# Earlier attention start: split input loads, the pad fill of the first scratch moved between queues, context weight splits folded into the batch loop, and a deeper row ring

A Trainium2 kernel in raw Bass, reviewed for correctness before it was run.

## The reference

~~~python
import numpy as np
import jax
import jax.numpy as jnp
def _softmax(x, axis=-1):
    return jax.nn.softmax(x, axis=axis)
def _gelu(x):
    return jax.nn.gelu(x, approximate=True)
def _silu(x):
    return jax.nn.silu(x)
def _sigmoid(x):
    return jax.nn.sigmoid(x)
def _layernorm(x, axis=-1, eps=1e-05):
    m = jnp.mean(x, axis=axis, keepdims=True)
    v = jnp.var(x, axis=axis, keepdims=True)
    return (x - m) / jnp.sqrt(v + eps)
def _scatter_add(tgt, idx, src, axis=0):
    return tgt.at[idx].add(src)
def _segment_sum(src, seg, n):
    return jax.ops.segment_sum(src, seg, n)
kernel_name = 'mk_decoder_postln_d1_seqx_r8_3b9038'
def setup_inputs(seed: int=0):
    np.random.seed(seed)
    _w = jnp.asarray
    def _rec_inputs():
        import jax
        import jax.numpy as jnp
        _rk = jax.random.key(seed)
        x = -0.000125 + 0.9999 * jax.random.normal(jax.random.fold_in(_rk, 1), (4, 256, 256), jnp.float32)
        _lenS = 256 - jax.random.randint(jax.random.fold_in(_rk, 7), (4,), 0, max(1, 256 // 4) + 1, jnp.int32)
        _lenS2 = 256 - jax.random.randint(jax.random.fold_in(_rk, 8), (4,), 0, max(1, 256 // 4) + 1, jnp.int32)
        itok_BxS_13_99985 = jax.random.randint(jax.random.fold_in(_rk, 11), (4, 256), 13, 99986, jnp.int32)
        _ctx_2048P = jax.random.normal(jax.random.fold_in(_rk, 12), (4, 16, 256), jnp.float32)
        _ctx_2048c = jax.random.dirichlet(jax.random.fold_in(_rk, 512), 0.3 * jnp.ones((16,), jnp.float32), (4, 256))
        _ctx_2048t = jnp.einsum('bsk,bkd->bsd', _ctx_2048c, _ctx_2048P)
        _ctx_2048t = _ctx_2048t * jax.lax.rsqrt(jnp.mean(jnp.square(_ctx_2048t)) + 1e-12) * 0.953939
        ctx_2048 = 6.82029e-06 + 0.0200006 * (_ctx_2048t + 0.3 * jax.random.normal(jax.random.fold_in(_rk, 612), (4, 256, 256), jnp.float32))
        return (x, itok_BxS_13_99985, ctx_2048)
    x, itok_BxS_13_99985, ctx_2048 = _rec_inputs()
    def _L0_attn_setup():
        import jax, jax.numpy as jnp
        import numpy as np
        HIDDEN = 256
        NUM_HEADS = 16
        HEAD_DIM = HIDDEN // NUM_HEADS
        RANK = 64
        BATCH = 1
        SEQ = 256
        key = jax.random.key(seed)
        k1, k2, k3, k4, k5 = jax.random.split(key, 5)
        s_in = 0.02
        return {'hidden_states': jax.random.normal(k1, (BATCH, SEQ, HIDDEN), jnp.float32), 'Wq': jax.random.normal(k2, (RANK, HIDDEN), jnp.float32) * s_in, 'Wk': jax.random.normal(k3, (RANK, HIDDEN), jnp.float32) * s_in, 'Wv': jax.random.normal(k4, (HIDDEN, HIDDEN), jnp.float32) * s_in, 'Wo': jax.random.normal(k5, (HIDDEN, HIDDEN), jnp.float32) * s_in}
    _L0_attn_all = _L0_attn_setup()
    _L0_attn_in = {k: v for k, v in _L0_attn_all.items() if k in ('Wq', 'Wk', 'Wv', 'Wo')}
    del _L0_attn_all
    def _L0_xattn_setup():
        import jax, jax.numpy as jnp
        import numpy as np
        B, S, D = (4, 512, 256)
        E = 4
        F = 1024 // E
        VOCAB = 12500
        key = jax.random.key(seed)
        k1, k2, k3, k4, k5 = jax.random.split(key, 5)
        hidden_states = jax.random.normal(k1, (B, S, D), dtype=jnp.float32)
        token_ids = jax.random.randint(k2, (B, S), 0, VOCAB, dtype=jnp.int64)
        Wg = jax.random.normal(k3, (E, F, D), dtype=jnp.float32) * 0.02
        Wu = jax.random.normal(k4, (E, F, D), dtype=jnp.float32) * 0.02
        Wd = jax.random.normal(k5, (E, D, F), dtype=jnp.float32) * 0.02
        return {'hidden_states': hidden_states, 'token_ids': token_ids, 'Wg': Wg, 'Wu': Wu, 'Wd': Wd}
    _L0_xattn_all = _L0_xattn_setup()
    _L0_xattn_in = {k: v for k, v in _L0_xattn_all.items() if k in ()}
    del _L0_xattn_all
    def _L0_ffn_setup():
        import jax, jax.numpy as jnp
        import numpy as np
        D_MODEL = 256
        D_FF = 1024
        N_EXPERTS = 4
        B, S = (2, 256)
        key = jax.random.key(seed)
        ks = jax.random.split(key, 6)
        scale = 0.02
        return {'hidden_states': jax.random.normal(ks[0], (B, S, D_MODEL), dtype=jnp.float32), 'Wr': jax.random.normal(ks[1], (D_MODEL, N_EXPERTS), dtype=jnp.float32) * scale, 'br': jnp.zeros((N_EXPERTS,), dtype=jnp.float32), 'Wg': jax.random.normal(ks[2], (N_EXPERTS, D_MODEL, D_FF), dtype=jnp.float32) * scale, 'Wu': jax.random.normal(ks[3], (N_EXPERTS, D_MODEL, D_FF), dtype=jnp.float32) * scale, 'Wd': jax.random.normal(ks[4], (N_EXPERTS, D_FF, D_MODEL), dtype=jnp.float32) * scale}
    _L0_ffn_all = _L0_ffn_setup()
    _L0_ffn_in = {k: v for k, v in _L0_ffn_all.items() if k in ('Wr', 'br', 'Wg', 'Wu', 'Wd')}
    del _L0_ffn_all
    return {'x': x, 'itok_BxS_13_99985': itok_BxS_13_99985, 'ctx_2048': ctx_2048, 'L0_attn_Wq': _L0_attn_in['Wq'], 'L0_attn_Wk': _L0_attn_in['Wk'], 'L0_attn_Wv': _L0_attn_in['Wv'], 'L0_attn_Wo': _L0_attn_in['Wo'], 'L0_ffn_Wr': _L0_ffn_in['Wr'], 'L0_ffn_br': _L0_ffn_in['br'], 'L0_ffn_Wg': _L0_ffn_in['Wg'], 'L0_ffn_Wu': _L0_ffn_in['Wu'], 'L0_ffn_Wd': _L0_ffn_in['Wd']}
def reference(x, itok_BxS_13_99985, ctx_2048, L0_attn_Wq, L0_attn_Wk, L0_attn_Wv, L0_attn_Wo, L0_ffn_Wr, L0_ffn_br, L0_ffn_Wg, L0_ffn_Wu, L0_ffn_Wd):
    import jax
    import jax.numpy as jnp
    def _L0_attn_ref(hidden_states, Wq, Wk, Wv, Wo):
        import jax, jax.numpy as jnp
        import numpy as np
        HIDDEN = 256
        NUM_HEADS = 16
        HEAD_DIM = HIDDEN // NUM_HEADS
        RANK = 64
        BATCH = 1
        SEQ = 256
        b, s, _ = hidden_states.shape
        qf = hidden_states @ Wq.T
        kf = hidden_states @ Wk.T
        head_f = jnp.ones((NUM_HEADS, RANK), hidden_states.dtype)
        scores = jnp.einsum('hr,bir,bjr->bhij', head_f, qf, kf)
        attn = jax.nn.softmax(scores.astype(jnp.float32), axis=-1).astype(hidden_states.dtype)
        v = (hidden_states @ Wv.T).reshape(b, s, NUM_HEADS, HEAD_DIM).transpose(0, 2, 1, 3)
        out = jnp.einsum('bhij,bhjd->bhid', attn, v)
        out = out.transpose(0, 2, 1, 3).reshape(b, s, HIDDEN)
        return out @ Wo.T
    def _L0_xattn_ref(hidden_states, token_ids, Wg, Wu, Wd):
        import jax, jax.numpy as jnp
        import numpy as np
        B, S, D = (4, 512, 256)
        E = 4
        F = 1024 // E
        VOCAB = 12500
        tokens_per_expert = VOCAB // E
        tid = jnp.clip(token_ids, 0, VOCAB - 1)
        expert_ids = jnp.minimum(tid // tokens_per_expert, E - 1)
        out = jnp.zeros_like(hidden_states)
        for e in range(E):
            g = jax.nn.silu(jnp.einsum('bsd,fd->bsf', hidden_states, Wg[e]))
            u = jnp.einsum('bsd,fd->bsf', hidden_states, Wu[e])
            y = jnp.einsum('bsf,df->bsd', g * u, Wd[e])
            out = jnp.where((expert_ids == e)[..., None], y, out)
        return out
    def _L0_ffn_ref(hidden_states, Wr, br, Wg, Wu, Wd):
        import jax, jax.numpy as jnp
        import numpy as np
        D_MODEL = 256
        D_FF = 1024
        N_EXPERTS = 4
        B, S = (2, 256)
        b, s, d = hidden_states.shape
        x = hidden_states.reshape(-1, d)
        logits = x @ Wr + br
        probs = jax.nn.softmax(logits, axis=-1)
        top_w, top_idx = jax.lax.top_k(probs, 1)
        g = jnp.einsum('td,edf->tef', x, Wg)
        u = jnp.einsum('td,edf->tef', x, Wu)
        h = jax.nn.silu(g) * u
        y = jnp.einsum('tef,efd->ted', h, Wd)
        sel = jnp.take_along_axis(y, top_idx[:, :, None], axis=1)[:, 0]
        out = sel * top_w
        return out.reshape(b, s, d)
    x = _layernorm(x + _L0_attn_ref(x, L0_attn_Wq, L0_attn_Wk, L0_attn_Wv, L0_attn_Wo), axis=-1)
    x = _layernorm(x + _L0_xattn_ref(x, itok_BxS_13_99985, ctx_2048, ctx_2048, ctx_2048), axis=-1)
    x = _layernorm(x + _L0_ffn_ref(x, L0_ffn_Wr, L0_ffn_br, L0_ffn_Wg, L0_ffn_Wu, L0_ffn_Wd), axis=-1)
    return x
_drawn_inputs = setup_inputs
def setup_inputs(seed=0):
    import zlib
    import numpy as np
    out = dict(_drawn_inputs(seed))
    spreads = {'L0_ffn_br': (0.0, 0.8)}
    factors = {'L0_attn_Wq': 6.098,
     'L0_attn_Wk': 5.497,
     'L0_attn_Wv': 4.701,
     'L0_attn_Wo': 4.74,
     'L0_ffn_Wr': 5.688,
     'L0_ffn_Wg': 4.804,
     'L0_ffn_Wu': 4.728,
     'L0_ffn_Wd': 4.749}
    for name, (base, spread) in spreads.items():
        noise = np.random.default_rng([zlib.crc32(name.encode()), seed]).standard_normal(out[name].shape)
        drawn = base * np.exp(spread * noise) if base else spread * noise
        out[name] = jnp.asarray(drawn.astype(out[name].dtype))
    for name, factor in factors.items():
        out[name] = (out[name] * factor).astype(out[name].dtype)
    return out
~~~

## The kernel before

This version passed the check below.

Parts that the change does not touch are left out, as marked.

~~~python
from contextlib import ExitStack
import numpy as np
import concourse.bass as bass
from concourse import mybir
ALU = mybir.AluOpType
ACT = mybir.ActivationFunctionType
AX = mybir.AxisListType
F32 = mybir.dt.float32
F32R = mybir.dt.float32r
BF16 = mybir.dt.bfloat16
I32 = mybir.dt.int32
P = 128
D = 256
DK = D // P
BATCH, SEQ = 4, 256
TOKENS = BATCH * SEQ
CHUNKS = TOKENS // P
RANK = 64
E = 4
VOCAB = 12500
PER_EXPERT = VOCAB // E
F = 1024
NQ = 4
FQ = F // NQ
T = (TOKENS + E * (P - 1)) // P
EPS = 1e-5
FAR = float(1 << 20)
TOK, LOG, ROW = D, D + 1, 264
REGION = TOKENS
BLOCKS2 = (E - 1) * (REGION // P) + T
RING = 4
PIECE = 512
GU = DK * 2 * FQ
CHUNK = GU + (FQ // P) * D
SLOTS = 3
CTX_CHUNK = (E // 2) * DK * D
N_CTX = 2
def route_kernel(nc, aw, xT_in, x_in, ids_in, wr_in, br_in, ctx_in, wffn_in, out):
    scr1 = nc.dram_tensor("x1_sorted", (T * P, ROW), F32).ap()
    scr2 = nc.dram_tensor("x2_sorted", (BLOCKS2 * P, ROW), F32).ap()
    with ExitStack() as ctx:
        def sb(name, shape, dt=F32):
            return ctx.enter_context(nc.sbuf_tensor(name, shape, dt))
        def sem(name):
            return ctx.enter_context(nc.semaphore(name))
        w_hi = sb("w_hi", [P, 2 * E * CHUNK], F32R)
        w_lo = sb("w_lo", [P, 2 * E * CHUNK], F32R)
        xr = sb("xr", [P, T * 2 * D], F32R)
        hT = sb("hT", [P, 2, 2, FQ], F32R)
        stage = sb("stage", [P, SLOTS, CHUNK])
        arena = sb("arena", [P, 9984])
        rows = sb("rows", [P, T, ROW])
        ring = sb("ring", [P, RING, ROW])
        gate = sb("gate", [P, 2, FQ])
        hid = sb("hid", [P, 2, FQ])
        x2T = sb("x2T", [P, D])
        padrow = sb("padrow", [P, ROW])
        ident = sb("ident", [P, P])
        below = sb("below", [P, P], BF16)
        ones = sb("ones", [P, P], BF16)
        ids = sb("ids", [P, CHUNKS], I32)
        wr = sb("wr", [P, DK, E])
        br = sb("br", [1, E])
# ... lines 64 to 110 left out
        def carve(n):
            cut[0] += n
            return arena[:, cut[0] - n:cut[0]]
        xT = carve(DK * TOKENS).rearrange("p (k n) -> p k n", k=DK)
        xn = carve(CHUNKS * D).rearrange("p (c d) -> p c d", c=CHUNKS)
        awt = carve(DK * (2 * RANK + 2 * D))
        wqk = awt[:, 0:DK * 2 * RANK].rearrange("p (k n) -> p k n", k=DK)
        wv = awt[:, 256:256 + DK * D].rearrange("p (k n) -> p k n", k=DK)
        woT = awt[:, 768:768 + DK * D].rearrange("p (k n) -> p k n", k=DK)
        wvo = carve(DK * D).rearrange("p (k n) -> p k n", k=DK)
        zt = carve(2 * 2 * D).rearrange("p (b c d) -> p b c d", b=2, c=2)
        at = carve(2 * 2 * SEQ).rearrange("p (b i j) -> p b i j", b=2, i=2)
        aT = carve(2 * 2 * SEQ).rearrange("p (b j i) -> p b j i", b=2, j=2)
        qk = carve(2 * 2 * SEQ).rearrange("p (b w i) -> p b w i", b=2, w=2)[0:RANK]
        acc = arena[:, 0:T * D].rearrange("p (t d) -> p t d", t=T)
        ctx_hi, ctx_lo = xr[:, 0:E * DK * D], xr[:, E * DK * D:2 * E * DK * D]
# ... lines 127 to 133 left out
        bank = [ctx.enter_context(nc.psum_tensor(f"bank{i}", [P, 512], F32)) for i in range(8)]
        pQK, pZ, pS, pT, pO, pR1, pW = bank[0], bank[1], bank[2:4], bank[4], bank[5], bank[6], bank[7]
        pX, pG, pH, pY, pC, pL, pR = bank[0], bank[1], bank[2], bank[3], bank[4], bank[5], bank[6]
        fX = [bank[0], bank[7]]
        fA, fH, fY = [bank[1], bank[5]], [bank[2], bank[6]], [bank[3], bank[4]]
        d_aw, d_xT, d_x, d_ids, d_wr = (sem(n) for n in ("d_aw", "d_xT", "d_x", "d_ids", "d_wr"))
        d_init1, d_init2 = sem("d_init1"), sem("d_init2")
        d_chunk = [sem(f"d_chunk{i}") for i in range(SLOTS)]
        d_rows = [sem(f"d_rows{t}") for t in range(T)]
        d_scat = [sem(f"d_scat{i}") for i in range(RING)]
        consts = sem("consts")
        pad_ready = sem("pad_ready")
        wvo_done, wvo_copied = sem("wvo_done"), sem("wvo_copied")
        m1_ready, r1_done, route1 = sem("m1_ready"), sem("r1_done"), sem("route1")
        qk_done, z_done, s_done, t_done, o_done = (sem(n) for n in ("qk_done", "z_done", "s_done", "t_done", "o_done"))
        qk_copied, z_copied, exp_done, aT_copied = (sem(n) for n in ("qk_copied", "z_copied", "exp_done", "aT_copied"))
        negmax_ready, o_read = sem("negmax_ready"), sem("o_read")
        var_ready, rstd_ready, row_ready = sem("var_ready"), sem("rstd_ready"), sem("row_ready")
# ... lines 152 to 163 left out
        def scat(n):
            return d_scat[n % RING], 16 * (n // RING + 1)
        def pieces(n):
            return CTX_CHUNK // PIECE if n < N_CTX else CHUNK // PIECE
# ... lines 168 to 171 left out
        def piece_list(n):
            got = []
            for i in range(pieces(n)):
                src = stage[:, n % SLOTS, i * PIECE:(i + 1) * PIECE]
                if n < N_CTX:
                    o = n * CTX_CHUNK + i * PIECE
                    got.append((src, ctx_hi[:, o:o + PIECE], ctx_lo[:, o:o + PIECE]))
                else:
                    q, e = divmod(n - N_CTX, E)
                    o = ((q % 2) * E + e) * CHUNK + i * PIECE
                    got.append((src, w_hi[:, o:o + PIECE], w_lo[:, o:o + PIECE]))
            return got
        all_pieces = [(n, i) + p for n in range(N_CTX + NQ * E) for i, p in enumerate(piece_list(n))]
        CTX_PIECES = pieces_to(N_CTX)
        Q_PIECES = E * pieces(N_CTX)
        share = [0, 0, 1, 2, 1, 2, 1, 2, 1, 2, 0]
        assert sum(share) == Q_PIECES and len(share) == T
        def quarter_pieces(q, t):
            a = CTX_PIECES + q * Q_PIECES + sum(share[:t])
            return range(a, a + share[t])
        items = [(q, t) for q in range(NQ) for t in range(T)]
        block = ctx.enter_context(nc.Block())
        @block.sync
        def _(sp):
            sp.dma_start(awt, aw).then_inc(d_aw, 16)
            sp.dma_start(ids[:], ids_in).then_inc(d_ids, 16)
            sp.dma_start(xT, xT_in.rearrange("p (k n) -> p k n", k=DK)).then_inc(d_xT, 16)
            sp.dma_start(xn, x_in.rearrange("p (c d) -> p c d", c=CHUNKS)).then_inc(d_x, 16)
            def load_chunk(n):
                if n >= SLOTS:
                    sp.wait_ge(split_lo, pieces_to(n - SLOTS + 1))
                src = ctx_in[:, n * CTX_CHUNK:(n + 1) * CTX_CHUNK] if n < N_CTX else wffn_in[n - N_CTX]
                sp.dma_start(stage[:, n % SLOTS, 0:pieces(n) * PIECE], src).then_inc(d_chunk[n % SLOTS], 16)
            for n in range(N_CTX + 2):
                load_chunk(n)
            sp.dma_start(wr[:], wr_in.rearrange("p (k n) -> p k n", k=DK)).then_inc(d_wr, 16)
            sp.dma_start(br[:], br_in).then_inc(d_wr, 16)
            sp.wait_ge(pad_ready, 1)
            sp.dma_start(scr2.rearrange("(p r) c -> p r c", p=P),
                         padrow[:].unsqueeze(1).broadcast_to([P, BLOCKS2, ROW])).then_inc(d_init2, 16)
            load_chunk(N_CTX + 2)
            for n in range(CHUNKS):
                sp.wait_ge(*scat(n))
            for t in range(T):
                sp.dma_start(rows[:, t, :], scr1[t * P:(t + 1) * P, :]).then_inc(d_rows[t], 16)
            load_chunk(N_CTX + 3)
            for n in range(N_CTX + 4, N_CTX + 7):
                load_chunk(n)
            for n in range(CHUNKS, CHUNKS + T):
                sp.wait_ge(*scat(n))
            sp.wait_ge(tables, 2)
            for t in range(T):
                r = sp.value_load(row2[0:1, t:t + 1], min_val=0, max_val=(BLOCKS2 - 1) * P)
                sp.dma_start(rows[:, t, :], scr2[bass.ds(r, P), :]).then_inc(d_rows[t], 16)
            for n in range(N_CTX + 7, N_CTX + NQ * E):
                load_chunk(n)
            for n in range(CHUNKS + T, CHUNKS + 2 * T):
                sp.wait_ge(*scat(n))
        @block.gpsimd
        def _(pool):
            def const(ins):
                ins.then_inc(consts, 1)
                const.n += 1
            const.n = 0
            g = nc.gpsimd
            const(g.memset(padrow[:], 0.0))
            const(g.memset(ident[:], 1.0))
            const(g.memset(below[:], 1.0))
# ... lines 240 to 242 left out
            const(g.iota(tok[:], pattern=[[P, CHUNKS]], base=0, channel_multiplier=1,
                         allow_small_or_imprecise_dtypes=True))
            const(g.iota(tile_no[:], pattern=[[1, T]], base=0, channel_multiplier=0,
                         allow_small_or_imprecise_dtypes=True))
            const(g.iota(fill[:], pattern=[[0, E], [P, CHUNKS]], base=0, channel_multiplier=0,
                         allow_small_or_imprecise_dtypes=True))
            const(g.iota(prio[:], pattern=[[-1, E]], base=E, channel_multiplier=0,
                         allow_small_or_imprecise_dtypes=True))
            const(g.iota(base2[:], pattern=[[REGION, E]], base=0, channel_multiplier=0,
                         allow_small_or_imprecise_dtypes=True))
            pool.wait_ge(consts, const.n)
            g.memset(padrow[:, TOK:TOK + 1], FAR).then_inc(pad_ready, 1)
            const(g.affine_select(out=ident[:], in_=ident[:], compare_op=ALU.is_equal, fill=0.0, base=0,
                                  pattern=[[-1, P]], channel_multiplier=1))
            const(g.affine_select(out=below[:], in_=below[:], compare_op=ALU.is_gt, fill=0.0, base=0,
                                  pattern=[[1, P]], channel_multiplier=-1))
            def split(k):
                _, _, src, hi, lo = all_pieces[k]
                pool.wait_ge(split_hi, k + 1)
                g.tensor_tensor(out=lo, in0=src, in1=hi.bitcast(F32), op=ALU.subtract).then_inc(split_lo, 1)
            def root(n, buf, width):
                pool.wait_ge(var_ready, n + 1)
                g.tensor_tensor(out=rstd[:, buf, 0:width], in0=mv[:, buf, 0:width, 1], in1=mhalf[:, 0:width],
                                op=ALU.pow).then_inc(rstd_ready, 1)
            for k in range(CTX_PIECES):
                split(k)
            pool.wait_ge(route1, 1)
            pool.wait_ge(d_init1, 16)
            done = CTX_PIECES
            for b in range(BATCH):
                root(LN1 + b, b % 2, 2)
                for i in range(2):
                    c = 2 * b + i
                    pool.wait_ge(row_ready, c + 1)
                    g.indirect_dma_start(out=scr1, out_offset=bass.IndirectOffsetOnAxis(ap=slot1[:, c:c + 1], axis=0),
                                         in_=ring[:, c % RING, :], in_offset=None, bounds_check=T * P - 1,
                                         oob_is_err=False).then_inc(d_scat[c % RING], 16)
                split(done)
                done += 1
            pool.wait_ge(d_init2, 16)
            for i in range(T + 4):
                if 1 <= i <= T:
                    root(LN2 + i - 1, (i - 1) % 2, 1)
                if 4 <= i:
                    t = i - 4
                    n = CHUNKS + t
                    pool.wait_ge(slot_ready, t + 1)
                    g.indirect_dma_start(out=scr2, out_offset=bass.IndirectOffsetOnAxis(ap=slot2[:, t:t + 1], axis=0),
                                         in_=ring[:, n % RING, :], in_offset=None, bounds_check=E * REGION - 1,
                                         oob_is_err=False).then_inc(d_scat[n % RING], 16)
                if done < CTX_PIECES + Q_PIECES:
                    split(done)
                    done += 1
            assert done == CTX_PIECES + Q_PIECES
            for q in range(NQ):
                for t in range(T):
                    if q < NQ - 1:
                        for k in quarter_pieces(q + 1, t):
                            split(k)
            for t in range(T):
                n = CHUNKS + T + t
                root(LN3 + t, t % 2, 1)
                pool.wait_ge(out_ready, t + 1)
                g.indirect_dma_start(out=out, out_offset=bass.IndirectOffsetOnAxis(ap=outidx[:, t:t + 1], axis=0),
                                     in_=ring[:, n % RING, 0:D], in_offset=None, bounds_check=TOKENS - 1,
                                     oob_is_err=False).then_inc(d_scat[n % RING], 16)
        @block.tensor
        def _(pe):
            mm, tr = nc.tensor.matmul, nc.tensor.transpose
            def split_mm(dst, xhi, xlo, whi, wlo, start, stop):
                mm(dst, xhi, whi, start=start, stop=False)
                mm(dst, xhi, wlo, start=False, stop=False)
                return mm(dst, xlo, whi, start=False, stop=stop)
            pe.wait_ge(d_aw, 16)
            for d in range(DK):
                for k in range(DK):
                    last = mm(pW[:, d * D:(d + 1) * D], wv[:, k, d * P:(d + 1) * P], woT[:, k, :],
                              start=k == 0, stop=k == DK - 1)
            last.then_inc(wvo_done, 1)
            pe.wait_ge(consts, 13)
            pe.wait_ge(m1_ready, CHUNKS)
            R1 = pR1[:, 0:CHUNKS * E]
            mm(R1, below[:], m1[:].rearrange("p c e -> p (c e)"), start=True, stop=False)
            mm(R1, ones[:], m1cum[:, 0:CHUNKS, :].rearrange("p c e -> p (c e)"), start=False, stop=True)
            mm(pR1[:, 64:64 + E], ones[:], m1cum[:, CHUNKS, :], start=True, stop=True).then_inc(r1_done, 1)
            def front(b):
                if b >= 1:
                    pe.wait_ge(qk_copied, 2 * b)
                for k in range(DK):
                    last = mm(pQK[:, 0:SEQ], wqk[:, k, :], xT[:, k, b * SEQ:(b + 1) * SEQ],
                              start=k == 0, stop=k == DK - 1)
                last.then_inc(qk_done, 1)
                pe.wait_ge(wvo_copied, 1)
                if b >= 1:
                    pe.wait_ge(z_copied, b)
                for i in range(2):
                    for k in range(DK):
                        o = b * SEQ + i * P
                        last = mm(pZ[:, i * D:(i + 1) * D], xT[:, k, o:o + P], wvo[:, k, :],
                                  start=k == 0, stop=k == DK - 1)
                last.then_inc(z_done, 1)
                pe.wait_ge(qk_copied, 2 * (b + 1))
                if b >= 2:
                    pe.wait_ge(exp_done, 2 * (b - 1))
                for i in range(2):
                    last = mm(pS[b % 2][:, i * SEQ:(i + 1) * SEQ], qk[:, b % 2, 0, i * P:(i + 1) * P],
                              qk[:, b % 2, 1, :], start=True, stop=True)
                last.then_inc(s_done, 1)
            def back(b):
                pe.wait_ge(exp_done, 2 * (b + 1))
                if b >= 1:
                    pe.wait_ge(aT_copied, b)
                for j in range(2):
                    for i in range(2):
                        last = tr(pT[:, j * SEQ + i * P:j * SEQ + (i + 1) * P],
                                  at[:, b % 2, i, j * P:(j + 1) * P], ident[:])
                last.then_inc(t_done, 1)
                pe.wait_ge(aT_copied, b + 1)
                pe.wait_ge(z_copied, b + 1)
                if b >= 1:
                    pe.wait_ge(o_read, 2 * b)
                for i in range(2):
                    for j in range(2):
                        last = mm(pO[:, i * D:(i + 1) * D], aT[:, b % 2, j, i * P:(i + 1) * P],
                                  zt[:, b % 2, j, :], start=j == 0, stop=j == 1)
                last.then_inc(o_done, 1)
            pe.wait_ge(d_xT, 16)
            front(0)
            for b in range(BATCH):
                if b + 1 < BATCH:
                    front(b + 1)
                back(b)
            def ctx_off(t):
                return pe.value_load(off1[0:1, t:t + 1], min_val=0, max_val=(E - 1) * DK * D)
            def tx(t):
                pe.wait_ge(d_rows[t], 16)
                if t >= 1:
                    pe.wait_ge(xlo_done, t)
                for k in range(DK):
                    last = tr(pX[:, k * P:(k + 1) * P], rows[:, t, k * P:(k + 1) * P], ident[:])
                last.then_inc(x_done, 1)
            def up(t):
                pe.wait_ge(xlo_done, t + 1)
                if t >= 1:
                    pe.wait_ge(h_done, t)
                off = ctx_off(t)
                for k in range(DK):
                    w = bass.ds(off + k * D, D)
                    last = split_mm(pG[:, 0:D], x1T(t, 0)[:, k * P:(k + 1) * P], x1T(t, 1)[:, k * P:(k + 1) * P],
                                    ctx_hi[:, w], ctx_lo[:, w], k == 0, k == DK - 1)
                last.then_inc(g_done, 1)
            def th(t):
                pe.wait_ge(h_done, t + 1)
                if t >= 1:
                    pe.wait_ge(hlo_done, t)
                for k in range(DK):
                    last = tr(pH[:, k * P:(k + 1) * P], hid[:, t % 2, k * P:(k + 1) * P], ident[:])
                last.then_inc(ht_done, 1)
            def down(t):
                pe.wait_ge(hlo_done, t + 1)
# ... lines 403 to 405 left out
                for k in range(DK):
                    w = bass.ds(off + k * D, D)
                    last = split_mm(pY[:, 0:D], hT[:, t % 2, 0, k * P:(k + 1) * P], hT[:, t % 2, 1, k * P:(k + 1) * P],
                                    ctx_hi[:, w], ctx_lo[:, w], k == 0, k == DK - 1)
                last.then_inc(y_done, 1)
            def tc(t):
                pe.wait_ge(x2_ready, t + 1)
                if t >= 1:
                    pe.wait_ge(c_copied, t)
                for k in range(DK):
                    last = tr(pC[:, k * P:(k + 1) * P], ring[:, (CHUNKS + t) % RING, k * P:(k + 1) * P], ident[:])
                last.then_inc(c_done, 1)
            def logits(t):
                pe.wait_ge(c_copied, t + 1)
                if t >= 1:
                    pe.wait_ge(mask_ready, t)
                for k in range(DK):
                    mm(pL[:, 0:E], x2T[:, k * P:(k + 1) * P], wr[:, k, :], start=k == 0, stop=False)
                mm(pL[:, 0:E], one_row[:], br[:], start=False, stop=True).then_inc(l_done, 1)
            def rank(t):
                pe.wait_ge(mask_ready, t + 1)
                if t >= 1:
                    pe.wait_ge(slot_ready, t)
                mm(pR[:, 0:E], below[:], m2[:, t, :], start=True, stop=False)
                mm(pR[:, 0:E], ones[:], m2cum[:, t, :], start=False, stop=True).then_inc(r_done, 1)
            pe.wait_ge(split_lo, CTX_PIECES)
            pe.wait_ge(tables, 1)
            pe.wait_ge(d_wr, 32)
# ... lines 434 to 439 left out
            pe.wait_ge(slot_ready, T)
            mm(pR[:, 0:E], ones[:], m2cum[:, T, :], start=True, stop=True).then_inc(n_done, 1)
            def ftx(t):
                pe.wait_ge(d_rows[t], 32)
                if t >= 2:
                    pe.wait_ge(xlo_done, T + t - 1)
                for k in range(DK):
                    last = tr(fX[t % 2][:, k * P:(k + 1) * P], rows[:, t, k * P:(k + 1) * P], ident[:])
                last.then_inc(x_done, 1)
            def w_off(t):
                return pe.value_load(off2[0:1, t:t + 1], min_val=0, max_val=(E - 1) * CHUNK)
            def fup(j):
                q, t = items[j]
                if t == 0:
                    pe.wait_ge(split_lo, CTX_PIECES + (q + 1) * Q_PIECES)
                if q == 0:
                    pe.wait_ge(xlo_done, T + t + 1)
# ... lines 457 to 459 left out
                for k in range(DK):
                    w = bass.ds(off + ((q % 2) * E * CHUNK + k * 2 * FQ), 2 * FQ)
                    last = split_mm(fA[j % 2][:, :], x2s(t, 0)[:, k * P:(k + 1) * P], x2s(t, 1)[:, k * P:(k + 1) * P],
                                    w_hi[:, w], w_lo[:, w], k == 0, k == DK - 1)
                last.then_inc(g_done, 1)
            def fth(j):
                pe.wait_ge(h_done, T + j + 1)
                if j >= 2:
                    pe.wait_ge(hlo_done, T + j - 1)
                for k in range(FQ // P):
                    last = tr(fH[j % 2][:, k * P:(k + 1) * P], hid[:, (T + j) % 2, k * P:(k + 1) * P], ident[:])
                last.then_inc(ht_done, 1)
            def fdown(j):
                q, t = items[j]
                pe.wait_ge(hlo_done, T + j + 1)
                if j >= 2:
                    pe.wait_ge(y_read, T + j - 1)
                b = (T + j) % 2
                off = w_off(t)
                for k in range(FQ // P):
                    w = bass.ds(off + ((q % 2) * E * CHUNK + GU + k * D), D)
                    last = split_mm(fY[j % 2][:, 0:D], hT[:, b, 0, k * P:(k + 1) * P], hT[:, b, 1, k * P:(k + 1) * P],
                                    w_hi[:, w], w_lo[:, w], k == 0, k == FQ // P - 1)
                last.then_inc(y_done, 1)
            pe.wait_ge(tables, 2)
            ftx(0)
            ftx(1)
            for i in range(len(items) + 2):
                if i + 2 < T:
                    ftx(i + 2)
                if i < len(items):
                    fup(i)
                if 1 <= i <= len(items):
                    fth(i - 1)
                if i >= 2:
                    fdown(i - 2)
        @block.scalar
        def _(act):
            a = nc.scalar.activation
            act.wait_ge(pad_ready, 1)
            act.dma_start(scr1.rearrange("(p r) c -> p r c", p=P),
                          padrow[:].unsqueeze(1).broadcast_to([P, T, ROW])).then_inc(d_init1, 16)
            def front(b):
                act.wait_ge(qk_done, b + 1)
                if b >= 2:
                    act.wait_ge(s_done, b - 1)
                for w in range(2):
                    a(qk[:, b % 2, w, :], pQK[w * RANK:(w + 1) * RANK, 0:SEQ], ACT.Copy).then_inc(qk_copied, 1)
                act.wait_ge(z_done, b + 1)
                if b >= 2:
                    act.wait_ge(o_done, b - 1)
                a(zt[:, b % 2, :, :].rearrange("p c d -> p (c d)"), pZ[:, :], ACT.Copy).then_inc(z_copied, 1)
            def exps(b):
                act.wait_ge(negmax_ready, b + 1)
                if b >= 2:
                    act.wait_ge(t_done, b - 1)
                for i in range(2):
                    a(at[:, b % 2, i, :], pS[b % 2][:, i * SEQ:(i + 1) * SEQ], ACT.Exp, bias=negmax[:, b % 2, i:i + 1],
                      accum_out=esum[:, b % 2, i:i + 1]).then_inc(exp_done, 1)
            def split(k):
                n, _, src, hi, _ = all_pieces[k]
                act.wait_ge(d_chunk[n % SLOTS], 16 * (n // SLOTS + 1))
                if n >= chunk_of(2, 0):
                    act.wait_ge(y_done, T + ((n - N_CTX) // E - 1) * T)
                a(hi, src, ACT.Copy).then_inc(split_hi, 1)
            front(0)
            exps(0)
            for k in range(CTX_PIECES):
                split(k)
            done = CTX_PIECES
            for b in range(BATCH):
                if b + 1 < BATCH:
                    front(b + 1)
                    exps(b + 1)
                act.wait_ge(t_done, b + 1)
                if b >= 2:
                    act.wait_ge(o_done, b - 1)
                a(aT[:, b % 2, :, :].rearrange("p j i -> p (j i)"), pT[:, :], ACT.Copy).then_inc(aT_copied, 1)
                split(done)
                done += 1
            def xhi(t):
                act.wait_ge(x_done, t + 1)
                if t >= 2:
                    act.wait_ge(g_done, t - 1)
                a(x1T(t, 0), pX[:, 0:D], ACT.Copy).then_inc(xhi_done, 1)
            def silu(t):
                act.wait_ge(g_done, t + 1)
                if t >= 2:
                    act.wait_ge(h_done, t - 1)
                a(gate[:, t % 2, :], pG[:, 0:D], ACT.Silu).then_inc(silu_done, 1)
            def evac(t):
                act.wait_ge(c_done, t + 1)
                if t >= 1:
                    act.wait_ge(l_done, t)
                a(x2T[:], pC[:, 0:D], ACT.Copy).then_inc(c_copied, 1)
            def hhi(t):
                act.wait_ge(ht_done, t + 1)
                if t >= 2:
                    act.wait_ge(y_done, t - 1)
                a(hT[:, t % 2, 0, :], pH[:, 0:D], ACT.Copy).then_inc(hhi_done, 1)
            xhi(0)
            for i in range(T + 2):
                for stage_of, t in ((xhi, i + 1), (silu, i), (evac, i - 2), (hhi, i)):
                    if 0 <= t < T and not (stage_of is xhi and t == 0):
                        stage_of(t)
                if done < CTX_PIECES + Q_PIECES:
                    split(done)
                    done += 1
            def fxhi(t):
                act.wait_ge(x_done, T + t + 1)
                if t == 0:
                    act.wait_ge(y_done, T)
                a(x2s(t, 0), fX[t % 2][:, 0:D], ACT.Copy).then_inc(xhi_done, 1)
            def fsilu(j):
                act.wait_ge(g_done, T + j + 1)
                act.wait_ge(h_done, T + j - 1)
                a(gate[:, (T + j) % 2, :], fA[j % 2][:, 0:FQ], ACT.Silu).then_inc(silu_done, 1)
            def fhhi(j):
                act.wait_ge(ht_done, T + j + 1)
                act.wait_ge(y_done, T + j - 1)
                a(hT[:, (T + j) % 2, 0, :], fH[j % 2][:, 0:FQ], ACT.Copy).then_inc(hhi_done, 1)
            fxhi(0)
            fxhi(1)
            for i in range(len(items) + 1):
# ... lines 584 to 589 left out
                if i < len(items):
                    q, t = items[i]
                    if q + 1 < NQ:
                        for k in quarter_pieces(q + 1, t):
                            split(k)
                if i == 3 * T:
                    a(lexp[:], rows[:, :, LOG:LOG + E], ACT.Exp).then_inc(lexp_done, 1)
        @block.vector
        def _(dve):
# ... lines 599 to 604 left out
            def tile_tables(count_bank, col):
                step(v.tensor_tensor(out=gt[:], in0=count_bank[:, col:col + E].unsqueeze(2).broadcast_to([P, E, CHUNKS]),
                                     in1=fill[:], op=ALU.is_gt))
                step(v.tensor_reduce(out=ntile[:], in_=gt[:], axis=AX.X, op=ALU.add))
                for e in range(1, E):
                    step(v.tensor_tensor(out=first[:, e:e + 1], in0=first[:, e - 1:e], in1=ntile[:, e - 1:e], op=ALU.add))
                step(v.tensor_tensor(out=past[:], in0=tile_no[:].unsqueeze(2).broadcast_to([P, T, E]),
                                     in1=first[:].unsqueeze(1).broadcast_to([P, T, E]), op=ALU.is_ge))
                step(v.tensor_reduce(out=expert[:], in_=past[:, :, 1:E], axis=AX.X, op=ALU.add))
            step(v.memset(first[:], 0.0))
# ... lines 615 to 617 left out
            step(v.memset(ge1[:, 0, :], 1.0))
            dve.wait_ge(d_ids, 16)
            step(v.tensor_copy(idf[:], ids[:]))
            for e in range(1, E):
                step(v.tensor_scalar(out=ge1[:, e, :], in0=idf[:], scalar1=float(e * PER_EXPERT), scalar2=None,
# ... lines 623 to 637 left out
            step(v.tensor_tensor(out=pos1[:], in0=pR1[:, 0:CHUNKS * E].rearrange("p (c e) -> p c e", e=E),
                                 in1=first128[:].unsqueeze(1).broadcast_to([P, CHUNKS, E]), op=ALU.add))
            step(v.tensor_tensor(out=pos1[:], in0=pos1[:], in1=m1[:], op=ALU.mult))
            step(v.tensor_reduce(out=slot1f[:], in_=pos1[:], axis=AX.X, op=ALU.add))
            v.tensor_copy(slot1[:], slot1f[:]).then_inc(route1, 1)
            def maxes(b):
                dve.wait_ge(s_done, b + 1)
                step(v.reduce_max(negmax[:, b % 2, :], pS[b % 2][:, :].rearrange("p (i j) -> p i j", i=2), AX.X))
                v.tensor_scalar(out=negmax[:, b % 2, :], in0=negmax[:, b % 2, :], scalar1=-1.0, scalar2=None,
                                op0=ALU.mult).then_inc(negmax_ready, 1)
            def norm(n, buf, i, row, done):
                dve.wait_ge(rstd_ready, n + 1)
                v.tensor_scalar(out=row, in0=row, scalar1=mv[:, buf, i, 0:1], scalar2=rstd[:, buf, i:i + 1],
                                op0=ALU.subtract, op1=ALU.mult).then_inc(done, 1)
            def moments(buf, width, rowsof):
                for i in range(width):
# ... lines 654 to 660 left out
            for b in range(BATCH):
# ... lines 662 to 665 left out
                for i in range(2):
                    c = 2 * b + i
                    if c >= RING:
                        dve.wait_ge(*scat(c - RING))
                    v.tensor_copy(ring[:, c % RING, TOK:TOK + 1], tok[:, c:c + 1])
                    v.memset(ring[:, c % RING, LOG:ROW], 0.0)
                    v.scalar_tensor_tensor(out=ring[:, c % RING, 0:D], in0=pO[:, i * D:(i + 1) * D],
                                           scalar=rinv[:, b % 2, i:i + 1], in1=xn[:, c, :],
                                           op0=ALU.mult, op1=ALU.add).then_inc(o_read, 1)
                dve.wait_ge(o_read, 2 * (b + 1))
                moments(b % 2, 2, [ring[:, (2 * b + i) % RING, 0:D] for i in range(2)])
                for i in range(2):
                    norm(LN1 + b, b % 2, i, ring[:, (2 * b + i) % RING, 0:D], row_ready)
            def ring_of(t):
                return (CHUNKS + t) % RING
            def xlo(t):
                dve.wait_ge(xhi_done, t + 1)
# ... lines 683 to 696 left out
            def resid(t):
                dve.wait_ge(y_done, t + 1)
                dve.wait_ge(*scat(CHUNKS + t - RING))
                r = ring[:, ring_of(t), 0:D]
                ins = v.tensor_tensor(out=r, in0=pY[:, 0:D], in1=rows[:, t, 0:D], op=ALU.add)
# ... lines 702 to 741 left out
            step(v.tensor_scalar(out=off2[:], in0=expert[:], scalar1=float(CHUNK), scalar2=None, op0=ALU.mult))
            step(v.tensor_tensor(out=pastf[:], in0=past[:], in1=first[:].unsqueeze(1).broadcast_to([P, T, E]), op=ALU.mult))
            step(v.reduce_max(begun[:], pastf[:], AX.X))
            step(v.tensor_tensor(out=begun[:], in0=tile_no[:], in1=begun[:], op=ALU.subtract))
# ... lines 746 to 774 left out
            def finish(t):
                n = CHUNKS + T + t
                dve.wait_ge(*scat(n - RING))
                dve.wait_ge(y_read, T + 3 * T + t + 1)
                r = ring[:, n % RING, 0:D]
                step(v.scalar_tensor_tensor(out=r, in0=acc[:, t, :], scalar=topw[:, t:t + 1], in1=rows[:, t, 0:D],
                                            op0=ALU.mult, op1=ALU.add))
                moments(t % 2, 1, [r])
            def finish_norm(t):
                norm(LN3 + t, t % 2, 0, ring[:, (CHUNKS + T + t) % RING, 0:D], out_ready)
            fxlo(0)
            fxlo(1)
# ... lines 787 to 801 left out
def kernel(**inputs):
# ... lines 803 to 811 left out
    wg, wu, wd = (np.asarray(inputs[f"L0_ffn_W{c}"]) for c in "gud")
    aw = np.concatenate([rows_first(np.concatenate([wq, wk], 0).T, DK), rows_first(wv, DK), rows_first(wo.T, DK)], 1)
    ctxT = np.concatenate([rows_first(ctx[e].T, DK) for e in range(E)], 1)
    chunks = []
# ... lines 816 to 820 left out
    arrays = {
        "in_attn_w": np.ascontiguousarray(aw),
        "in_xT": rows_first(x.T, DK),
        "in_x_tok": rows_first(x, CHUNKS),
# ... lines 825 to 831 left out
    args = [nc.dram_tensor(n, a.shape, mybir.dt.from_np(a.dtype), kind="ExternalInput").ap() for n, a in arrays.items()]
    out = nc.dram_tensor("out_tokens", (TOKENS, D), F32, kind="ExternalOutput").ap()
    route_kernel(nc, *args, out)
    got = run_bass_kernel_spmd(nc, [arrays], core_ids=[0]).results[0]["out_tokens"]
    return got.reshape(BATCH, SEQ, D)
~~~

## The change

The change shortens the start of the kernel. The attention weights and `xT` are each loaded in two parts, so that the first query/key product can begin once its own columns and the first batch's tokens are in SBUF. The `ids` load goes to the scalar queue, and the fill of `scr1` goes to the sync queue. The hi/lo split of the context weights no longer precedes the batch loop but is done one piece per batch inside the existing loops, and the row ring grows from four to six slots so that normalised rows wait less on scatters.

~~~diff
--- before.py
+++ after.py
@@ -25,11 +25,12 @@
 T = (TOKENS + E * (P - 1)) // P
 EPS = 1e-5
 FAR = float(1 << 20)
 TOK, LOG, ROW = D, D + 1, 264
+QKW = DK * 2 * RANK
 REGION = TOKENS
 BLOCKS2 = (E - 1) * (REGION // P) + T
-RING = 4
+RING = 6
 PIECE = 512
 GU = DK * 2 * FQ
 CHUNK = GU + (FQ // P) * D
 SLOTS = 3
@@ -192,11 +193,16 @@
         items = [(q, t) for q in range(NQ) for t in range(T)]
         block = ctx.enter_context(nc.Block())
         @block.sync
         def _(sp):
-            sp.dma_start(awt, aw).then_inc(d_aw, 16)
-            sp.dma_start(ids[:], ids_in).then_inc(d_ids, 16)
-            sp.dma_start(xT, xT_in.rearrange("p (k n) -> p k n", k=DK)).then_inc(d_xT, 16)
+            xT_rows = xT_in.rearrange("p (k n) -> p k n", k=DK)
+            sp.dma_start(awt[:, 0:QKW], aw[:, 0:QKW]).then_inc(d_aw, 16)
+            sp.dma_start(xT[:, :, 0:SEQ], xT_rows[:, :, 0:SEQ]).then_inc(d_xT, 16)
+            sp.dma_start(awt[:, QKW:], aw[:, QKW:]).then_inc(d_aw, 16)
+            sp.dma_start(xT[:, :, SEQ:], xT_rows[:, :, SEQ:]).then_inc(d_xT, 16)
+            sp.wait_ge(pad_ready, 1)
+            sp.dma_start(scr1.rearrange("(p r) c -> p r c", p=P),
+                         padrow[:].unsqueeze(1).broadcast_to([P, T, ROW])).then_inc(d_init1, 16)
             sp.dma_start(xn, x_in.rearrange("p (c d) -> p c d", c=CHUNKS)).then_inc(d_x, 16)
             def load_chunk(n):
                 if n >= SLOTS:
                     sp.wait_ge(split_lo, pieces_to(n - SLOTS + 1))
@@ -205,9 +211,8 @@
             for n in range(N_CTX + 2):
                 load_chunk(n)
             sp.dma_start(wr[:], wr_in.rearrange("p (k n) -> p k n", k=DK)).then_inc(d_wr, 16)
             sp.dma_start(br[:], br_in).then_inc(d_wr, 16)
-            sp.wait_ge(pad_ready, 1)
             sp.dma_start(scr2.rearrange("(p r) c -> p r c", p=P),
                          padrow[:].unsqueeze(1).broadcast_to([P, BLOCKS2, ROW])).then_inc(d_init2, 16)
             load_chunk(N_CTX + 2)
             for n in range(CHUNKS):
@@ -263,13 +268,11 @@
             def root(n, buf, width):
                 pool.wait_ge(var_ready, n + 1)
                 g.tensor_tensor(out=rstd[:, buf, 0:width], in0=mv[:, buf, 0:width, 1], in1=mhalf[:, 0:width],
                                 op=ALU.pow).then_inc(rstd_ready, 1)
-            for k in range(CTX_PIECES):
-                split(k)
             pool.wait_ge(route1, 1)
             pool.wait_ge(d_init1, 16)
-            done = CTX_PIECES
+            done = 0
             for b in range(BATCH):
                 root(LN1 + b, b % 2, 2)
                 for i in range(2):
                     c = 2 * b + i
@@ -312,9 +315,19 @@
             def split_mm(dst, xhi, xlo, whi, wlo, start, stop):
                 mm(dst, xhi, whi, start=start, stop=False)
                 mm(dst, xhi, wlo, start=False, stop=False)
                 return mm(dst, xlo, whi, start=False, stop=stop)
+            def qk_of(b):
+                if b >= 1:
+                    pe.wait_ge(qk_copied, 2 * b)
+                for k in range(DK):
+                    last = mm(pQK[:, 0:SEQ], wqk[:, k, :], xT[:, k, b * SEQ:(b + 1) * SEQ],
+                              start=k == 0, stop=k == DK - 1)
+                last.then_inc(qk_done, 1)
             pe.wait_ge(d_aw, 16)
+            pe.wait_ge(d_xT, 16)
+            qk_of(0)
+            pe.wait_ge(d_aw, 32)
             for d in range(DK):
                 for k in range(DK):
                     last = mm(pW[:, d * D:(d + 1) * D], wv[:, k, d * P:(d + 1) * P], woT[:, k, :],
                               start=k == 0, stop=k == DK - 1)
@@ -326,13 +339,9 @@
             mm(R1, ones[:], m1cum[:, 0:CHUNKS, :].rearrange("p c e -> p (c e)"), start=False, stop=True)
             mm(pR1[:, 64:64 + E], ones[:], m1cum[:, CHUNKS, :], start=True, stop=True).then_inc(r1_done, 1)
             def front(b):
                 if b >= 1:
-                    pe.wait_ge(qk_copied, 2 * b)
-                for k in range(DK):
-                    last = mm(pQK[:, 0:SEQ], wqk[:, k, :], xT[:, k, b * SEQ:(b + 1) * SEQ],
-                              start=k == 0, stop=k == DK - 1)
-                last.then_inc(qk_done, 1)
+                    qk_of(b)
                 pe.wait_ge(wvo_copied, 1)
                 if b >= 1:
                     pe.wait_ge(z_copied, b)
                 for i in range(2):
@@ -365,10 +374,10 @@
                     for j in range(2):
                         last = mm(pO[:, i * D:(i + 1) * D], aT[:, b % 2, j, i * P:(i + 1) * P],
                                   zt[:, b % 2, j, :], start=j == 0, stop=j == 1)
                 last.then_inc(o_done, 1)
-            pe.wait_ge(d_xT, 16)
             front(0)
+            pe.wait_ge(d_xT, 32)
             for b in range(BATCH):
                 if b + 1 < BATCH:
                     front(b + 1)
                 back(b)
@@ -495,11 +504,9 @@
                     fdown(i - 2)
         @block.scalar
         def _(act):
             a = nc.scalar.activation
-            act.wait_ge(pad_ready, 1)
-            act.dma_start(scr1.rearrange("(p r) c -> p r c", p=P),
-                          padrow[:].unsqueeze(1).broadcast_to([P, T, ROW])).then_inc(d_init1, 16)
+            act.dma_start(ids[:], ids_in).then_inc(d_ids, 16)
             def front(b):
                 act.wait_ge(qk_done, b + 1)
                 if b >= 2:
                     act.wait_ge(s_done, b - 1)
@@ -523,11 +530,9 @@
                     act.wait_ge(y_done, T + ((n - N_CTX) // E - 1) * T)
                 a(hi, src, ACT.Copy).then_inc(split_hi, 1)
             front(0)
             exps(0)
-            for k in range(CTX_PIECES):
-                split(k)
-            done = CTX_PIECES
+            done = 0
             for b in range(BATCH):
                 if b + 1 < BATCH:
                     front(b + 1)
                     exps(b + 1)
~~~

## The check

The check is the build for the chip, then a run in the instruction-level simulator with its race detector on. The run must end, and the outputs must be finite and agree with the reference within bounds. The ways it can end:

A. it passes
B. a data race: two accesses to the same memory (SBUF, PSUM or DRAM) that nothing orders, a PSUM bank conflict among them
C. a semaphore race: a wait that different increments can meet, or an increment or clear that is not ordered with a wait and can change what the wait sees
D. deadlock or hang: instructions wait on each other for ever, whether the build finds the cycle, the simulator stops, or the run times out
E. NaN or inf turns up in an output or on the way
F. wrong values: finite, but they differ from the reference by more than the check allows
G. a read of memory that was never written or still holds another tile's data, or an access out of bounds
H. the build refuses the kernel: no space, an operand or instruction that the hardware rules do not allow, or a check of the builder such as low-precision accumulation
I. the chip stops the program with an error

## The review, before the run

**Split loads of `awt` and `xT` (least trust).** The sync queue issues four transfers with no wait between them:
- `awt[:, 0:QKW]` on `d_aw`
- `xT[:, :, 0:SEQ]` on `d_xT`
- `awt[:, QKW:]` on `d_aw`
- `xT[:, :, SEQ:]` on `d_xT`

TensorE then does `pe.wait_ge(d_aw, 16)`, `pe.wait_ge(d_xT, 16)` and `qk_of(0)`. Each semaphore can reach 32, and both of its transfers are in flight when the wait for 16 is evaluated.

Nothing says the 16 came from the first transfer. The Trainium skill's DMA page states that completion is not FIFO per issuing engine. It adds that two DMAs in flight on one semaphore can satisfy an intermediate count before the first has landed. So 16 may be the second transfer alone, or a mixture such as 10 + 6. `qk_of(0)` would then read `wqk` or `xT[:, k, 0:256]` before they are written.

The rest of the kernel avoids this pattern:
- `d_wr` carries two loads but is only waited at 32, the full total.
- `d_chunk` has one semaphore per slot, and reissue is gated by `split_lo`.
- `d_rows[t]` reaches 32 only after the first load's consumers are done.
- `d_scat` has one semaphore per ring slot.

The later waits, `pe.wait_ge(d_aw, 32)` and `pe.wait_ge(d_xT, 32)`, are sound. The two waits for 16 are not.

**Split counts.** T = 11, `CTX_PIECES` = 4 and `Q_PIECES` = 12, so 16 pieces are due. GpSimd does 4 in the batch loop and 12 of its T+4 = 15 later trips, so the assert holds. ScalarE does 4 and then 12 of T+2 = 13 trips. TensorE's `pe.wait_ge(split_lo, CTX_PIECES)` is met after batch 3.

**Deadlock through `load_chunk`.**
- Chunk 3 waits for `split_lo` 2, reached in batch 1. That needs `xn` and `d_init1`, both issued earlier on sync.
- `wr`, `br` and the `scr2` fill queue behind chunk 3, but are first needed after the batch loop.
- Chunk 4 waits for 4, reached in batch 3.
- Chunk 5 waits for 7, reached in GpSimd trip i = 2. Its rows were loaded before that wait. ScalarE first needs chunk 5 at piece 13, trip i = 9.

No cycle was found. ScalarE and GpSimd still split the same piece number on matching trips.

**Ring of six.** `d_scat`, `scat(n)`, `ring_of`, the `tc` operand and every visible reuse wait are expressed through `RING`. Chunk 6 waits for `scat(0)`, and `resid(0)` uses slot 2 after `scat(2)`. The last scatter, n = 29, is in range. The eight phase-one rows touch all six slots, so the `LOG:ROW` memset initialises each.

**Scratch fills.** `scr1` still waits for `pad_ready` and signals `d_init1`, which GpSimd awaits before scattering. The `scr2` fill follows that same `pad_ready` wait on the sync queue, and `d_init2` still guards it.

**PSUM.** The hoisted query/key product writes bank 0, `pW` is bank 7 and `pR1` is bank 6. ScalarE reads bank 0 only after `qk_done`, and `qk_of(b)` waits for `qk_copied` 2b. No new bank overlap.

**Layout.** `QKW` = 256 matches the start of `wv` at 256. Batch 0 uses only tokens 0–255 in both `qk_of(0)` and `front(0)`. The wait for 32 precedes `front(1)`.

**Space.** Two more slots add 2,112 bytes per partition. The visible tensors come to about 208.5 kB, against about 208 KiB (about 212,800 bytes) usable by the skill's SBUF page. The hidden small tables probably fit in the remaining 4.3 kB or so, but this is tight.

**Numerics.** The arithmetic is unchanged; only the order of independent work moves.

Chances: A 14%, B 6%, C 70%, D 3%, E 1%, F 1%, G 1%, H 4%, I 0%.

Forecast: C.

## The result

The version failed with a semaphore race.

~~~text
SemaphoreRace: PE (I-590) waits for semaphore $100 d_aw >= 16, which can be met by SP (I-52) (incremented it to 16) and also by SP (I-54) (incremented it to 32): on hardware the wait may pass after either.
~~~

## The repair

A later version passed the same check. Against the failing version:

~~~diff
--- before.py
+++ after.py
@@ -131,19 +131,20 @@
             return xr[:, o:o + D]
         def x2s(t, part):
             o = t * 2 * D + part * D
             return xr[:, o:o + D]
         bank = [ctx.enter_context(nc.psum_tensor(f"bank{i}", [P, 512], F32)) for i in range(8)]
         pQK, pZ, pS, pT, pO, pR1, pW = bank[0], bank[1], bank[2:4], bank[4], bank[5], bank[6], bank[7]
         pX, pG, pH, pY, pC, pL, pR = bank[0], bank[1], bank[2], bank[3], bank[4], bank[5], bank[6]
         fX = [bank[0], bank[7]]
         fA, fH, fY = [bank[1], bank[5]], [bank[2], bank[6]], [bank[3], bank[4]]
-        d_aw, d_xT, d_x, d_ids, d_wr = (sem(n) for n in ("d_aw", "d_xT", "d_x", "d_ids", "d_wr"))
+        d_aqk, d_avo, d_xT0, d_xT, d_x, d_ids, d_wr = (
+            sem(n) for n in ("d_aqk", "d_avo", "d_xT0", "d_xT", "d_x", "d_ids", "d_wr"))
         d_init1, d_init2 = sem("d_init1"), sem("d_init2")
         d_chunk = [sem(f"d_chunk{i}") for i in range(SLOTS)]
         d_rows = [sem(f"d_rows{t}") for t in range(T)]
         d_scat = [sem(f"d_scat{i}") for i in range(RING)]
         consts = sem("consts")
         pad_ready = sem("pad_ready")
         wvo_done, wvo_copied = sem("wvo_done"), sem("wvo_copied")
         m1_ready, r1_done, route1 = sem("m1_ready"), sem("r1_done"), sem("route1")
         qk_done, z_done, s_done, t_done, o_done = (sem(n) for n in ("qk_done", "z_done", "s_done", "t_done", "o_done"))
@@ -189,21 +190,21 @@
         assert sum(share) == Q_PIECES and len(share) == T
         def quarter_pieces(q, t):
             a = CTX_PIECES + q * Q_PIECES + sum(share[:t])
             return range(a, a + share[t])
         items = [(q, t) for q in range(NQ) for t in range(T)]
         block = ctx.enter_context(nc.Block())
         @block.sync
         def _(sp):
             xT_rows = xT_in.rearrange("p (k n) -> p k n", k=DK)
-            sp.dma_start(awt[:, 0:QKW], aw[:, 0:QKW]).then_inc(d_aw, 16)
-            sp.dma_start(xT[:, :, 0:SEQ], xT_rows[:, :, 0:SEQ]).then_inc(d_xT, 16)
-            sp.dma_start(awt[:, QKW:], aw[:, QKW:]).then_inc(d_aw, 16)
+            sp.dma_start(awt[:, 0:QKW], aw[:, 0:QKW]).then_inc(d_aqk, 16)
+            sp.dma_start(xT[:, :, 0:SEQ], xT_rows[:, :, 0:SEQ]).then_inc(d_xT0, 16)
+            sp.dma_start(awt[:, QKW:], aw[:, QKW:]).then_inc(d_avo, 16)
             sp.dma_start(xT[:, :, SEQ:], xT_rows[:, :, SEQ:]).then_inc(d_xT, 16)
             sp.wait_ge(pad_ready, 1)
             sp.dma_start(scr1.rearrange("(p r) c -> p r c", p=P),
                          padrow[:].unsqueeze(1).broadcast_to([P, T, ROW])).then_inc(d_init1, 16)
             sp.dma_start(xn, x_in.rearrange("p (c d) -> p c d", c=CHUNKS)).then_inc(d_x, 16)
             def load_chunk(n):
                 if n >= SLOTS:
                     sp.wait_ge(split_lo, pieces_to(n - SLOTS + 1))
                 src = ctx_in[:, n * CTX_CHUNK:(n + 1) * CTX_CHUNK] if n < N_CTX else wffn_in[n - N_CTX]
@@ -317,22 +318,22 @@
                 mm(dst, xhi, wlo, start=False, stop=False)
                 return mm(dst, xlo, whi, start=False, stop=stop)
             def qk_of(b):
                 if b >= 1:
                     pe.wait_ge(qk_copied, 2 * b)
                 for k in range(DK):
                     last = mm(pQK[:, 0:SEQ], wqk[:, k, :], xT[:, k, b * SEQ:(b + 1) * SEQ],
                               start=k == 0, stop=k == DK - 1)
                 last.then_inc(qk_done, 1)
-            pe.wait_ge(d_aw, 16)
-            pe.wait_ge(d_xT, 16)
+            pe.wait_ge(d_aqk, 16)
+            pe.wait_ge(d_xT0, 16)
             qk_of(0)
-            pe.wait_ge(d_aw, 32)
+            pe.wait_ge(d_avo, 16)
             for d in range(DK):
                 for k in range(DK):
                     last = mm(pW[:, d * D:(d + 1) * D], wv[:, k, d * P:(d + 1) * P], woT[:, k, :],
                               start=k == 0, stop=k == DK - 1)
             last.then_inc(wvo_done, 1)
             pe.wait_ge(consts, 13)
             pe.wait_ge(m1_ready, CHUNKS)
             R1 = pR1[:, 0:CHUNKS * E]
             mm(R1, below[:], m1[:].rearrange("p c e -> p (c e)"), start=True, stop=False)
@@ -370,19 +371,19 @@
                 pe.wait_ge(z_copied, b + 1)
                 if b >= 1:
                     pe.wait_ge(o_read, 2 * b)
                 for i in range(2):
                     for j in range(2):
                         last = mm(pO[:, i * D:(i + 1) * D], aT[:, b % 2, j, i * P:(i + 1) * P],
                                   zt[:, b % 2, j, :], start=j == 0, stop=j == 1)
                 last.then_inc(o_done, 1)
             front(0)
-            pe.wait_ge(d_xT, 32)
+            pe.wait_ge(d_xT, 16)
             for b in range(BATCH):
                 if b + 1 < BATCH:
                     front(b + 1)
                 back(b)
             def ctx_off(t):
                 return pe.value_load(off1[0:1, t:t + 1], min_val=0, max_val=(E - 1) * DK * D)
             def tx(t):
                 pe.wait_ge(d_rows[t], 16)
                 if t >= 1:
~~~

## Which parts matter

Each of these was run through the same check:

- only the part of the repair at lines 379 to 379 (from `pe.wait_ge(d_xT, 32)`) of the failing version: failed with a semaphore race, as before
- the repair without its part at lines 379 to 379 (from `pe.wait_ge(d_xT, 32)`) of the failing version: deadlocked ("DeadlockException: Deadlock detected! / simulate(): machine quiescent with 27 timeline(s) still parked — deadlock: /   core 0 I-311: parked on SemWait { wait: SyncWait { sync_type: semaphore, id: 147, ant_name: Some("var_ready"), wait_mode: sem_ge_imm, wait_value: Some(1), wait_reg: None }, receive_overhead_ns: 35 }")

## Why

**The fault.** The change cuts the load of `awt` into two transfers and lets both count on one semaphore:
- `sp.dma_start(awt[:, 0:QKW], aw[:, 0:QKW]).then_inc(d_aw, 16)`
- `sp.dma_start(awt[:, QKW:], aw[:, QKW:]).then_inc(d_aw, 16)`

The sync queue issues both with no wait between them. TensorE then waits for a partial total, `pe.wait_ge(d_aw, 16)`, to mean that the first part has landed.

Before the change, one transfer counted on `d_aw`, so 16 was its full count. After it, the total is 32 and 16 is an intermediate value. The first transfer does not have to finish before increments of the second begin to count.

**The message.** Only two transfers increment `d_aw`. I-52, which takes it to 16, is therefore the load of the first `QKW` = 256 columns, and I-54, which takes it to 32, is the load of the rest. I-590 is the only wait for 16 on `d_aw`, the one in front of `qk_of(0)`. The checker objects because increments of either transfer can meet that wait. The later `pe.wait_ge(d_aw, 32)` needs both transfers in full and is sound.

`d_xT` has the same shape: two unordered transfers and a `pe.wait_ge(d_xT, 16)` before `qk_of(0)`. The printed message does not name it.

**What the repair does.** It gives each transfer its own semaphore: `d_aqk`, `d_avo`, `d_xT0` and `d_xT`. Every wait becomes 16, the full count of one transfer. This cures the fault and does not merely silence the check. `qk_of(0)` now waits for exactly the two transfers whose bytes it reads, and no other increment reaches those semaphores.

**The part runs.** Changing only `pe.wait_ge(d_xT, 32)` to 16 failed with a semaphore race as before, because it leaves `d_aw` as it was. That line is no cure by itself.

It is a needed companion of the rename, as the other run shows. Without it the repaired kernel deadlocks:
- Only the load of `xT[:, :, SEQ:]` still counts on `d_xT`, so that semaphore stops at 16.
- In TensorE's order, `front(0)` comes first, then the wait for 32, then the loop that holds `front(1)` and `back(0)`. TensorE stops at the wait and never reaches `back(0)`, which increments `o_done`.
- On VectorE, the row update that reads `pO` stands before `moments`. Without `back(0)` there is no attention output to read, so `moments` is not reached. The lines with its wait for `pO` and with the body of `moments` are left out.
- On GpSimd, `root` waits for `var_ready`. The printed parked wait is for value 1, that is `n + 1` with `n` = 0, so the first root never starts.

**Unrelated lines.** The repair keeps `RING = 6`, the `ids` load on the scalar queue, the `scr1` fill on the sync queue, `done = 0` with the folded splits, and the hoisted `qk_of`. That version passes, so none of them causes the failure.

**Not settled.** No run repairs `d_aw` alone, so it is not shown that `d_xT` would be reported next (not run). Waiting for 32 on both semaphores before `qk_of(0)` should also remove the ambiguity, at the cost of the early start (not run).

## On a chip

Yes, it can do harm: the Trainium skill's DMA page says that with two transfers in flight on one semaphore, early completions of the later one can fill the count before the earlier one has fully landed, and reports stale reads observed on trn2 in one test program. Here `qk_of(0)` could multiply columns of `wqk` or `xT` that have not arrived and give wrong scores without an error. That this kernel would hit the window on a chip was not run.

## The review in hindsight

The forecast was right in letter and place. The deciding step was counting transfers against the wait: "Each semaphore can reach 32, and both of its transfers are in flight when the wait for 16 is evaluated." The comparison with `d_wr`, `d_chunk`, `d_rows` and `d_scat` showed what a sound pattern looks like in the same kernel.

There is one real flaw in the explanation: "So 16 may be the second transfer alone". Both `awt` loads span 128 partitions, so each uses 16 DMA engines, and both are issued on one queue. An engine's semaphore increment lands only after that engine's earlier writes, the first transfer's increment included. Sixteen increments from the second transfer would therefore imply the first had landed. The harmful case is the mixture the review also gave, "10 + 6", where fast engines finish both parts while slow ones have not finished the first.

The clearance of the split counts, the `load_chunk` order, the ring of six and the scratch fills is borne out by the repaired version, which keeps them all and passes.

## What to carry to other kernels

When one load is cut into parts so that work can start on the first, give each part its own semaphore, or wait only for the full total of all parts that can be in flight. While several transfers on one semaphore are in flight, a wait for a partial total does not say which transfer supplied the increments, even on one queue. When a semaphore is split, recompute every wait on the old name: a threshold left at the old total may never be reached, as in the run here that deadlocked.
